# A change to a kernel

A Trainium2 kernel in raw Bass. Each change is traced through the code before it is run; then its result is given, and at the end why.

## The inputs

The reference program's inputs, by name, type and shape:

~~~text
x: float32 [4, 256, 256]
ctx_512: float32 [4, 256, 64]
g_xattn: float32 [1]
g_ffn: float32 [1]
L0_xattn_W0: float32 [8, 64, 32]
L0_xattn_a_self0: float32 [8, 32]
L0_xattn_a_neigh0: float32 [8, 32]
L0_xattn_b0: float32 [8, 32]
L0_xattn_W1: float32 [8, 256, 32]
L0_xattn_a_self1: float32 [8, 32]
L0_xattn_a_neigh1: float32 [8, 32]
L0_xattn_b1: float32 [8, 32]
L0_ffn_router_w: float32 [16, 256]
L0_ffn_router_bias: float32 [16]
L0_ffn_Wu: float32 [16, 256, 128]
L0_ffn_Wg: float32 [16, 256, 128]
L0_ffn_Wd: float32 [16, 128, 256]
L0_ffn_Su: float32 [1, 256, 256]
L0_ffn_Sg: float32 [1, 256, 256]
L0_ffn_Sd: float32 [1, 256, 256]
~~~

## The kernel

This version passes the check below. Parts that the changes do not touch are left out, as marked.

~~~python
from contextlib import ExitStack
import concourse.bass as bass
from concourse import mybir
F32 = mybir.dt.float32
F32R = mybir.dt.float32r
U32 = mybir.dt.uint32
I32 = mybir.dt.int32
ALU = mybir.AluOpType
ACT = mybir.ActivationFunctionType
AX = mybir.AxisListType
P = 128
HEADS, F_OUT = 8, 32
# ... lines 13 to 16 left out
EXPERTS, SHARED = 16, 2
STEPS = EXPERTS + SHARED
PAIRS = HEADS // 2
TOP = 2
HALF = P // 2
X_SLOTS, Y_SLOTS, R_SLOTS, W_SLOTS, W_AHEAD = 7, 4, 8, 5, 2
UNITS = ((0, 0), (1, 0), (2, 0), (3, 0), (0, 1), (1, 1), (2, 1), (3, 1))
MASK_SLOT = {0: 1, 1: 2, 2: 3}
SLOT = {u: k for k, u in enumerate(UNITS)}
GROUPS = 4
def flamingo_block(nc, x, ctx_t, gates, w0, w1, a_self, a_neigh, b0, b1, router_t, router_bias,
                   wu, wg, su, sg, wd, sd, out):
    B, N, D = x.shape
    T = N // P
    C = D // P
# ... lines 32 to 35 left out
    NU = len(UNITS)
# ... lines 37 to 40 left out
    RW = D + 2
    x_rows = nc.dram_tensor("x_rows", [EXPERTS * TOKENS + P, RW], F32)
    y_tok = nc.dram_tensor("y_tok", [Y_SLOTS * P + TOP * TOKENS, D], F32)
    x_view = x.rearrange("g (t p) d -> g p t d", p=P)
    out_view = out.rearrange("g (t p) d -> g p t d", p=P)
    y_view = y_tok[Y_SLOTS * P:Y_SLOTS * P + TOP * TOKENS, :].rearrange("(g p k t) d -> g p (k t d)", g=B, p=P, k=TOP)
    with ExitStack() as ctx:
        def sb(name, shape, dt=F32):
            return ctx.enter_context(nc.sbuf_tensor(name, shape, dt))
        def psum(name, shape):
            return ctx.enter_context(nc.psum_tensor(name, shape, F32))
        def sem(name):
            return ctx.enter_context(nc.semaphore(name))
# ... lines 54 to 56 left out
        earlier = sb("earlier", [P, P], F32R)
        ones = sb("ones", [P, P], F32R)
        seen_f = sb("seen_f", [P, EXPERTS])
# ... lines 60 to 86 left out
        rbias = sb("rbias", [P, EXPERTS])
# ... lines 88 to 120 left out
        n_rstd = sb("n_rstd", [P, B, T])
        n_shift = sb("n_shift", [P, B, T])
        x_hat = sb("x_hat", [P, 2, TOP, T, RW])
        x_t = sb("x_t", [P, B, C, N])
# ... lines 125 to 141 stand in the diff
        n_tiles = sb("n_tiles", [P, EXPERTS])
        cum_e = rows_t[:].rearrange("p (n e) -> p n e", e=EXPERTS)
        cum = sb("cum", [P, EXPERTS])
        whole = sb("whole", [P, EXPERTS])
# ... lines 146 to 150 left out
        last_hat = prob[:].rearrange("p a c n -> p (a c n)")[:, 0:TOP * T * RW].rearrange(
            "p (k t w) -> p k t w", k=TOP, t=T)
        rows_of = [x_hat[:, 0], x_hat[:, 1], x_hat[:, 0], last_hat]
# ... lines 154 to 162 left out
        y_got = [t[:].rearrange("p a c n -> p (a c n)").rearrange("p (g k f) -> p g k f", g=2, k=TOP)[:, i]
                 for t in (prob, mask_t) for i in range(2)]
        ps_edge = [psum(f"ps_edge{i}", [P, 2, N]) for i in range(2)]
        ps_rows = psum("ps_rows", [P, 2, N])
        ps_own = ps_rows[:, 1, 0:1]
        ps_feat = psum("ps_feat", [P, C, HF])
        ps_pv = psum("ps_pv", [P, PAIRS, N])
# ... lines 170 to 176 stand in the diff
        ps_y = [ps_pv[:, 0, :], ps_pv[:, 2, :]]
        x_landed = [sem(f"x{a}_landed") for a in range(B)]
        ctx_landed = [sem(f"ctx{a}_landed") for a in range(B)]
        gates_landed = sem("gates_landed")
# ... lines 181 to 187 left out
        router_const, zeros_ready, zeroed = sem("router_const"), sem("zeros_ready"), sem("zeroed")
# ... lines 189 to 196 left out
        rows_q_ready, t_ps, t_nat_ready = sem("rows_q_ready"), sem("t_ps"), sem("t_nat_ready")
# ... lines 198 to 204 left out
        z_done, elu_act, elu_sum, z_turned, h1_ready = (sem("z_done"), sem("elu_act"), sem("elu_sum"),
                                                        sem("z_turned"), sem("h1_ready"))
        x2_ready, n_var_ready, n_rstd_ready = sem("x2_ready"), sem("n_var_ready"), sem("n_rstd_ready")
        xhat_ready, xhat_turned, xhat_copied = sem("xhat_ready"), sem("xhat_turned"), sem("xhat_copied")
# ... lines 209 to 215 stand in the diff
        table_turned, table_i_ready = sem("table_turned"), sem("table_i_ready")
        up_done, tanh_done, q_done = sem("up_done"), sem("tanh_done"), sem("q_done")
        ug_read, down_done, base_ready = sem("ug_read"), sem("down_done"), sem("base_ready")
        tile_landed = [sem(f"tile_landed{i}") for i in range(X_SLOTS)]
# ... lines 220 to 225 left out
        y_landed = [[sem(f"y_landed{g}_{k}") for k in range(TOP)] for g in range(B)]
# ... lines 227 to 229 left out
        W = B * C * N
        clears = ((EXPERTS * TOKENS + P) * RW + P * W - 1) // (P * W)
        def unit(k):
            return UNITS[k] if 0 <= k < NU else (None, None)
# ... lines 234 to 237 left out
        def _(sp):
# ... lines 239 to 253 left out
            sp.dma_start(rbias[:], router_bias.partition_broadcast(P)).then_inc(router_landed, 16)
            zeros = x_t[:].rearrange("p a c n -> p (a c n)")
            flat = x_rows[:].rearrange("r d -> (r d)")
            def clear(i):
                w = min(W, (EXPERTS * TOKENS + P) * RW // P - i * W)
                sp.dma_start(flat[i * P * W:i * P * W + P * w].rearrange("(p f) -> p f", p=P), zeros[:, 0:w]
# ... lines 260 to 263 left out
            for k, (routed, shared) in enumerate(((wu, su), (wg, sg))):
# ... lines 265 to 270 left out
            def load_tile(j):
                if j % 4 == 0:
                    x_of[0] = [nc.values_load_multi_w_load_instructions(
                        table_i[0:1, 1, i * TILES + j:i * TILES + j + 4], engines=[mybir.EngineType.SP], min_val=0,
                        max_val=EXPERTS * TOKENS, skip_runtime_bounds_check_because="tables() makes no larger row")[1]
                        for i in range(2)]
                if j == 0:
                    for a in range(B):
                        sp.wait_ge(scattered[a], 16 * TOP * T)
# ... lines 280 to 300 left out
        def _(pool):
            steps = [0]
            def link(ins):
                ins.then_inc(pool_step, 1)
                steps[0] += 1
                pool.wait_ge(pool_step, steps[0])
# ... lines 307 to 312 left out
            pool.memset(ones[:].bitcast(F32), 1.0).then_inc(const_ready, 1)
# ... lines 314 to 330 left out
            def mask_scale(a):
                pool.wait_ge(x_landed[a], 16)
                if a:
                    pool.wait_ge(x_max_ready, a)
                    pool.wait_ge(mask_ready, a)
                    for t in range(T):
                        pool.tensor_scalar(x_less[:, t], x_res[:, a, t], x_max[:, a, t:t + 1], None, ALU.subtract)
                pool.wait_ge(m_var_ready, a + 1)
                link(pool.tensor_tensor(m_rstd[:, a], m_var[:, a], minus_half[:], ALU.pow))
                pool.tensor_scalar(m_scale[:, a], m_rstd[:, a], MASK_SCALE, None, ALU.mult
                                   ).then_inc(m_scale_ready, 1)
            def rows_split(k):
# ... lines 343 to 345 left out
                pool.tensor_tensor(rows_r[:, k % 2], rows_q[:], rows_h[:].bitcast(F32), ALU.subtract
                                   ).then_inc(rows_r_ready, 1)
            def scale_features(k):
# ... lines 349 to 351 left out
                if i == 1:
                    pool.wait_ge(gat_landed[1], 64)
                    link(pool.tensor_tensor(feat_raw[:], feat_raw[:],
                                            b1_bc[:].unsqueeze(1).to_broadcast([P, C, HF]), ALU.add))
# ... lines 356 to 359 left out
                pool.tensor_tensor(feat[:, k % 2, :, :, 0:F_OUT], raw,
                                   weight.to_broadcast([P, C, HEADS, F_OUT]), ALU.mult
                                   ).then_inc(feat_ready, 1)
            def norm_rstd(a):
# ... lines 364 to 367 left out
                link(pool.tensor_tensor(n_rstd[:, a], n_var[:, a], minus_half[:], ALU.pow))
                for t in range(T):
                    last = pool.tensor_scalar(n_shift[:, a, t:t + 1], meanvar[:, t, 0:1], n_rstd[:, a, t:t + 1],
                                              -1.0, ALU.mult, ALU.mult)
                last.then_inc(n_rstd_ready, 1)
            def name_rows(a):
                if a == 2:
                    pool.wait_ge(scattered[0], 16 * TOP * T)
                if a == B - 1:
                    pool.wait_ge(pv_done, PAIRS * NU)
                pool.iota(rows_of[a][:, :, :, D], pattern=[[T, TOP], [1, T]], base=Y_SLOTS * P + a * TOP * N,
                          channel_multiplier=TOP * T, allow_small_or_imprecise_dtypes=True).then_inc(rows_named, 1)
            def router_constants():
                pool.affine_select(out=earlier_f, in_=earlier_f, compare_op=ALU.is_gt, fill=0.0, base=0,
                                   pattern=[[1, P]], channel_multiplier=-1).then_inc(router_const, 1)
                pool.affine_select(out=upto[:], in_=upto[:], compare_op=ALU.is_ge, fill=0.0, base=0,
                                   pattern=[[1, EXPERTS], [-1, EXPERTS]], channel_multiplier=0
                                   ).then_inc(router_const, 1)
                for tile, pattern, base, along in (
                        (seen_f, [[TOKENS // P, EXPERTS]], 0, 0), (fills, [[TOKENS, EXPERTS], [HALF, TOKENS // HALF]], 0, 0),
                        (tile_no, [[0, 1]], 0, 1), (tile_row, [[0, 1]], 0, HALF), (spare, [[P, Y_SLOTS]], 0, 1)):
                    pool.iota(tile[:], pattern=pattern, base=base, channel_multiplier=along,
                              allow_small_or_imprecise_dtypes=True).then_inc(router_const, 1)
# ... lines 391 to 397 stand in the diff
                pool.wait_ge(weighed_ready, a + 1)
                pool.wait_ge(rows_named, a + 1)
                if a == 0:
                    pool.wait_ge(zeroed, 16 * clears)
                for t in ts:
                    for k in range(TOP):
                        pool.indirect_dma_start(
                            x_rows[:], bass.IndirectOffsetOnAxis(pos[:, a, k, t:t + 1], 0), rows_of[a][:, k, t, :], None
# ... lines 406 to 419 left out
            for k in range(NU):
                if graph_after(k - 2, 1) is not None:
                    norm_rstd(graph_after(k - 2, 1))
                if k + 1 < NU:
# ... lines 424 to 426 left out
                if k + 1 < NU:
# ... lines 428 to 441 left out
        def _(act):
            def row_exps(k):
# ... lines 444 to 446 left out
                act.activation(t_over[:], ps_own, ACT.Relu, bias=row_max[:, 0:1]).then_inc(row_terms, 1)
                act.activation(own[:], ps_own, ACT.Copy, scale=of_s[:, 0:1]).then_inc(row_terms, 1)
                act.wait_ge(row_terms, 3 * k + 1)
                act.activation(top[:], row_max[:], ACT.Identity, bias=t_over[:, 0:1], scale=SLOPE / (1.0 - SLOPE)
                               ).then_inc(row_terms, 1)
                act.wait_ge(row_terms, 3 * k + 3)
                act.activation(t_bias[:], top[:], ACT.Identity, bias=own[:, 0:1], scale=of_top[:, 0:1]
                               ).then_inc(t_bias_ready, 1)
                act.wait_ge(t_bias_ready, k + 1)
                act.activation(rows_t[:], ps_rows[:, 0], ACT.Relu, bias=t_bias[:, 0:1], scale=t_scale[:, 0:1]
# ... lines 457 to 461 left out
                act.activation(rows_q[:], rows_t[:], ACT.Exp, bias=t_room[:, 0:1], scale=-1.0
                               ).then_inc(rows_q_ready, 1)
                act.wait_ge(rows_q_ready, k + 1)
# ... lines 465 to 470 left out
            def evict_t(k):
# ... lines 472 to 475 left out
                act.activation(t_nat[:, k % 2].rearrange("p c j h -> p (c j h)"),
                               ps_nat[:, 1, 0:C * 3 * HEADS], ACT.Copy).then_inc(t_nat_ready, 1)
# ... lines 478 to 483 left out
            def elu(k):
# ... lines 485 to 490 left out
                act.activation(att[:], z[:], ACT.Exp).then_inc(elu_exp, 1)
                act.wait_ge(elu_exp, k + 1)
                act.activation(z[:], z[:], ACT.Relu).then_inc(elu_act, 1)
            def last_elu():
                act.wait_ge(x2_ready, B - 1)
                for t in range(T):
                    act.wait_ge(half_z, t + 1)
# ... lines 498 to 503 stand in the diff
                    act.wait_ge(feat_ps, SLOT[(a - 2, 1)] + 1)
                act.activation(h1_t[:, a % 2].rearrange("p c n -> p (c n)"), ps_mix, ACT.Copy, bias=-1.0
                               ).then_inc(h1_ready, 1)
            def mask_exp(a):
# ... lines 508 to 510 left out
                for t in range(T):
                    last = act.activation(mask[:, t], x_less[:, t], ACT.Exp, scale=m_scale[:, a, t:t + 1])
                last.then_inc(mask_ready, 1)
            def take_gate(a):
                act.wait_ge(m_scale_ready, a + 1)
                act.activation(x_res[:, a].rearrange("p t d -> p (t d)"), x_res[:, a].rearrange("p t d -> p (t d)"),
                               ACT.Identity, bias=less_gate[:, 0:1]).then_inc(xg_ready, 1)
# ... lines 518 to 521 left out
            def evict_hat(a):
                act.wait_ge(xhat_turned, a + 1)
                if a == 0:
                    act.wait_ge(zeroed, 16 * clears)
                act.activation(x_t[:, a].rearrange("p c n -> p (c n)"), ps_mix, ACT.Copy
                               ).then_inc(x_t_ready, 1)
            def hat(a):
                act.wait_ge(n_rstd_ready, a + 1)
                if a == 2:
                    act.wait_ge(scattered[0], 16 * TOP * T)
                for t in range(T):
                    last = act.activation(rows_of[a][:, 0, t, 0:D], x_res[:, a, t], ACT.Identity,
                                          bias=n_shift[:, a, t:t + 1], scale=n_rstd[:, a, t:t + 1])
                last.then_inc(xhat_ready, 1)
            def copy_hat(a):
                act.wait_ge(xhat_ready, a + 1)
# ... lines 538 to 545 stand in the diff
                    evict_h1(graph_after(k - 2, 0))
                if h == 1 and 0 <= before < NU:
                    evict_pv(before, 1)
                if h == 1 and 0 <= after < NU:
# ... lines 550 to 555 left out
                if h == 5 and 0 <= before < NU:
                    elu(before)
                if h == 5 and 0 <= after < NU:
# ... lines 559 to 561 left out
                if h == 6 and 0 <= after < NU:
                    evict_features(after)
                if h == 7 and 0 <= k < NU:
                    evict_pv(k, 0)
            def gate_tanh(s):
                act.wait_ge(up_done, s + 1)
                if s >= 2:
                    act.wait_ge(ug_read, s - 1)
                act.activation(th[:, s % 2], ps_edge[s % 2][:, 0, :], ACT.Tanh, scale=0.5).then_inc(tanh_done, 1)
# ... lines 571 to 604 left out
            for k in range(NU - 2):
                for h in range(HEADS):
                    task(k, h)
            k = NU - 2
# ... lines 609 to 615 left out
            evict_hat(0)
# ... lines 617 to 619 left out
            hat(1)
            elu(k)
            evict_hat(1)
            copy_hat(1)
# ... lines 624 to 634 stand in the diff
            evict_hat(3)
            copy_hat(3)
            route_exp(3)
            for s in range(2, BEGUN):
                gate_tanh(s)
# ... lines 640 to 649 left out
            for s in range(BEGUN, SHARED_STEPS):
                gate_tanh(s)
# ... lines 652 to 656 left out
        def _(dve):
            marks = [0, 0]
            def mark(ins):
                ins.then_inc(dve_step, 1)
                marks[0] += 1
            def settle():
                dve.wait_ge(dve_step, marks[0])
            def link(ins):
                mark(ins)
                settle()
            def row_masks():
                dve.wait_ge(const_ready, 8)
                mark(dve.tensor_reduce(kind[:], pick[:], AX.X, ALU.add))
                mark(dve.tensor_tensor(of_head[:], pick[:, 3, :], pick[:, 4, :], ALU.add))
                mark(dve.memset(t_room[:], ROOM))
                settle()
                mark(dve.tensor_copy(sel_row[:], of_head[:].unsqueeze(2).to_broadcast([P, HEADS, P])))
                mark(dve.tensor_tensor(of_own[:], kind[:, 3:4], kind[:, 4:5], ALU.add))
                mark(dve.tensor_tensor(of_top[:], kind[:, 1:2], kind[:, 2:3], ALU.add))
                mark(dve.tensor_tensor(of_s[:], kind[:, 0:1], kind[:, 1:2], ALU.subtract))
                mark(dve.scalar_tensor_tensor(t_scale[:], kind[:, 1:2], -1.0 / (1.0 - SLOPE), kind[:, 0:1],
                                              ALU.mult, ALU.add))
                settle()
                mark(dve.tensor_tensor(of_s[:], of_s[:], of_own[:], ALU.add))
                link(dve.tensor_tensor(t_scale[:], t_scale[:], of_own[:], ALU.subtract))
                dve.scalar_tensor_tensor(t_scale[:], kind[:, 2:3], -SLOPE / (1.0 - SLOPE), t_scale[:],
                                         ALU.mult, ALU.add).then_inc(masks_ready, 1)
            def gat_weights(i, sides=(0, 1)):
                K, c = w_raw[i].shape[0], w_raw[i].shape[1]
                if i == 0:
                    K = F_IN
                if 0 in sides:
                    if i == 1:
                        mark(dve.memset(w_rows[i][:], 0.0))
                    dve.wait_ge(gat_landed[i], 64)
                if i == 0:
                    both = w_raw[0][0:K].to_broadcast([K, 2, HF])
                    link(dve.tensor_tensor(w_prod[0:K], both, a_all[0:K, 0:2, :], ALU.mult))
                    link(dve.tensor_reduce(w_score[0:K], w_prod[0:K].rearrange("p c (h o) -> p c h o", h=HEADS),
                                           AX.X, ALU.add))
                prod = w_prod[0:K, 0:c, :]
                for side in sides:
                    a = a_bc[i][side]
                    if i == 1:
                        link(dve.tensor_tensor(prod, w_raw[i][0:K],
                                               a[0:K, :].unsqueeze(1).to_broadcast([K, c, HF]), ALU.mult))
                        link(dve.tensor_reduce(w_score[0:K, 0:c], prod.rearrange("p c (h o) -> p c h o", h=HEADS),
                                               AX.X, ALU.add))
                    for cc in range(c):
                        to = w_rows[i][0:K, cc, :].rearrange("p (g q) -> p g q", g=GROUPS)[:, :, 8 * side:8 * side + 8]
                        of = w_score[0:K, side if i == 0 else cc, :].rearrange("p (v g) -> p g v", v=2)
                        last = dve.tensor_scalar(to.rearrange("p g (v r) -> p g v r", v=2),
                                                 of.unsqueeze(3).to_broadcast([K, GROUPS, 2, 4]),
                                                 1.0 - SLOPE, None, ALU.mult)
                        if side == 0 or cc < c - 1:
                            mark(last)
                if 1 in sides:
                    last.then_inc(gat_ready, 1)
            def moments(src, of_var, ready):
                for t in range(T):
                    mark(dve.bn_stats(stats[:, t, :], src[:, t, :]))
# ... lines 718 to 721 left out
                dve.scalar_tensor_tensor(of_var, meanvar[:, :, 1], EPS, meanvar[:, :, 1], ALU.add, ALU.max).then_inc(ready, 1)
            def mask_stats(a):
# ... lines 724 to 728 left out
                else:
                    dve.tensor_reduce(x_max[:, a], x_res[:, a], AX.X, ALU.max).then_inc(x_max_ready, 1)
                moments(x_res[:, a], m_var[:, a], m_var_ready)
            def row_maxima(k):
# ... lines 733 to 735 left out
                dve.tensor_reduce(row_max[:], ps_rows[:, 0], AX.X, ALU.max).then_inc(row_max_ready, 1)
# ... lines 737 to 742 left out
            def edge(k, h):
# ... lines 744 to 751 left out
                for c in range(C):
                    last = dve.scalar_tensor_tensor(prob[:, n % 4, c, :], ps_edge[n // 2 % 2][:, h % 2, :],
                                                    t_nat[:, k % 2, c, 0, h:h + 1], mask_t[:, a, c, :],
                                                    ALU.max, ALU.mult)
                last.then_inc(p_done, 1)
            def normalise(k):
                dve.wait_ge(pv_turned, k + 1)
                pv = ps_nat[:].rearrange("p t (h o) -> p t h o", h=HEADS)
                link(dve.reciprocal(inv_sum[:].unsqueeze(3), pv[:, :, :, F_OUT:HO]))
                if k:
                    dve.wait_ge(elu_sum, k)
                dve.tensor_tensor(z[:].rearrange("p t (h o) -> p t h o", h=HEADS), pv[:, :, :, 0:F_OUT],
                                  inv_sum[:].unsqueeze(3).to_broadcast([P, T, HEADS, F_OUT]), ALU.mult
                                  ).then_inc(z_done, 1)
            def add_elu(k):
                a, i = UNITS[k]
                dve.wait_ge(elu_act, k + 1)
                dve.scalar_tensor_tensor(att[:], att[:], 1.0, z[:], ALU.min, ALU.add).then_inc(elu_sum, 1)
                if i == 1:
                    dve.wait_ge(elu_sum, k + 1)
                    dve.wait_ge(xg_ready, a + 1)
                    dve.scalar_tensor_tensor(x_res[:, a], att[:], gate[:, 0:1], x_res[:, a],
                                             ALU.mult, ALU.add).then_inc(x2_ready, 1)
            def last_normalise():
                dve.wait_ge(pv_turned, NU)
                pv = ps_nat[:].rearrange("p t (h o) -> p t h o", h=HEADS)
                link(dve.reciprocal(inv_sum[:].unsqueeze(3), pv[:, :, :, F_OUT:HO]))
                dve.wait_ge(elu_sum, NU - 1)
                for t in range(T):
                    last = dve.tensor_tensor(z[:, t].rearrange("p (h o) -> p h o", h=HEADS), pv[:, t, :, 0:F_OUT],
                                             inv_sum[:, t].unsqueeze(2).to_broadcast([P, HEADS, F_OUT]), ALU.mult)
                    last.then_inc(half_z, 1)
            def last_sums():
# ... lines 785 to 787 left out
                for t in range(T):
                    dve.wait_ge(half_elu, t + 1)
                    link(dve.scalar_tensor_tensor(att[:, t], att[:, t], 1.0, z[:, t], ALU.min, ALU.add))
                    dve.scalar_tensor_tensor(x_res[:, a, t], att[:, t], gate[:, 0:1], x_res[:, a, t],
                                             ALU.mult, ALU.add).then_inc(half_sum, 1)
                    dve.wait_ge(half_sum, t + 1)
                    mark(dve.bn_stats(stats[:, t, :], x_res[:, a, t, :]))
                settle()
                for t in range(T):
                    mark(dve.bn_aggr(meanvar[:, t, :], stats[:, t, :]))
                settle()
                dve.scalar_tensor_tensor(n_var[:, a], meanvar[:, :, 1], EPS, meanvar[:, :, 1], ALU.add, ALU.max
                                         ).then_inc(n_var_ready, 1)
            def last_hat():
                a = B - 1
                dve.wait_ge(n_rstd_ready, a + 1)
                dve.wait_ge(pv_done, PAIRS * NU)
                for t in range(T):
                    last = dve.tensor_scalar(rows_of[a][:, 0, t, 0:D], x_res[:, a, t], meanvar[:, t, 0:1],
                                             n_rstd[:, a, t:t + 1], ALU.subtract, ALU.mult)
                last.then_inc(xhat_ready, 1)
            def norm_stats(a):
                dve.wait_ge(x2_ready, a + 1)
                if a:
                    dve.wait_ge(n_rstd_ready, a)
                moments(x_res[:, a], n_var[:, a], n_var_ready)
            def top_two_in(a):
# ... lines 815 to 826 stand in the diff
                for t in range(T):
# ... lines 828 to 855 stand in the diff
                link(dve.reciprocal(r_inv[:], r_sum[:]))
                dve.scalar_tensor_tensor(rows_of[a][:, :, :, D + 1], r_top[:], half_gate[:, 0:1],
                                         r_inv[:].unsqueeze(1).to_broadcast([P, TOP, T]), ALU.mult, ALU.mult
# ... lines 859 to 873 stand in the diff
                link(dve.tensor_tensor(cum_e, upto[:],
                                       n_tiles[:].unsqueeze(1).to_broadcast([P, EXPERTS, EXPERTS]), ALU.mult))
                link(dve.tensor_reduce(cum[:], cum_e, AX.X, ALU.add))
                link(dve.tensor_scalar(whole[:], cum[:], tile_no[:, 0:1], None, ALU.is_le))
                mark(dve.tensor_reduce(table[:, 0:1], whole[:], AX.X, ALU.add))
                link(dve.tensor_tensor(past[:], whole[:], n_tiles[:], ALU.mult))
                link(dve.tensor_reduce(n_past[:], past[:], AX.X, ALU.add))
                link(dve.scalar_tensor_tensor(off_row[:], n_past[:], -float(HALF), tile_row[:], ALU.mult, ALU.add))
                link(dve.scalar_tensor_tensor(table[:, 1:2], table[:, 0:1], float(TOKENS), off_row[:],
                                              ALU.mult, ALU.add))
                mark(dve.tensor_scalar(table[:, 1:2], table[:, 1:2], float(EXPERTS * TOKENS), None, ALU.min))
                dve.tensor_scalar(table[:, 0:1], table[:, 0:1], float(EXPERTS - 1), None, ALU.min
                                  ).then_inc(table_ready, 1)
            def whole_tables():
                dve.wait_ge(table_turned, 1)
                dve.tensor_copy(table_i[:], ps_route[0:1, 0:2 * P].rearrange("p (k q) -> p k q", k=2)[:, :, 0:2 * TILES]
                                ).then_inc(table_i_ready, 1)
            def task(k, h):
                before, after = k - 1, k + 1
                if h == 0 and 0 <= after < NU:
# ... lines 894 to 898 left out
                if h == 4 and 0 <= before < NU:
                    normalise(before)
                if h == 6 and 0 <= before < NU:
                    add_elu(before)
                if h == 6 and 0 <= after < NU:
                    feature_weights(after)
            def shared_step(s):
                u, gt = ps_edge[s % 2][:, 0, :], ps_edge[s % 2][:, 1, :]
                dve.wait_ge(tanh_done, s + 1)
                dve.scalar_tensor_tensor(hid[:, s % 2], th[:, s % 2], 1.0, u, ALU.add, ALU.mult).then_inc(q_done, 1)
# ... lines 909 to 911 left out
                dve.scalar_tensor_tensor(hid_out[:, s % 2], hid[:, s % 2], half_gate[:, 0:1], gt, ALU.mult, ALU.mult
                                         ).then_inc(ug_read, 1)
            def base(g, ts=range(T)):
                dve.wait_ge(down_done, SHARED * (g + 1))
                at = slice(ts[0], ts[-1] + 1)
                dve.tensor_tensor(x_res[:, g, at], ps_acc[g % 2][:, at], x_res[:, g, at], ALU.add).then_inc(base_ready, 1)
# ... lines 918 to 922 left out
            def pick_weights(j, e):
                if j >= W_SLOTS:
                    dve.wait_ge(y_done, j - W_SLOTS + 1)
                mark(dve.tensor_copy(up_now[:, j % W_SLOTS].rearrange("p k f -> p (k f)"),
                                     up_w[:, bass.ds(e, 1), :, :].rearrange("p s k f -> p (s k f)")))
                settle()
                dve.tensor_copy(down_now[:, j % W_SLOTS], down_w[:, bass.ds(e, 1), :].rearrange("p s d -> p (s d)")
                                ).then_inc(picked, 1)
            def tile_hid(j):
                u, gt = ps_edge[j % 2][:, 0, 0:P], ps_edge[j % 2][:, 0, P:2 * P]
                dve.wait_ge(th_done, j + 1)
                dve.scalar_tensor_tensor(hid_r[:, j % 2], th_r[:, j % 2], 1.0, u, ALU.add, ALU.mult
# ... lines 935 to 938 left out
                dve.tensor_tensor(h_r[:, j % 2], hid_r[:, j % 2], gt, ALU.mult).then_inc(h_done, 1)
            def bring(g, k, ts=range(T)):
# ... lines 941 to 943 left out
                else:
                    settle()
                at = slice(ts[0], ts[-1] + 1)
                got = y_got[g][:, k].rearrange("p (t d) -> p t d", t=T)
                last = dve.tensor_tensor(x_res[:, g, at], got[:, at], x_res[:, g, at], ALU.add)
                if k == 0:
                    mark(last)
                else:
                    last.then_inc(rows_out, 1)
            def last_half():
                dve.wait_ge(added, 1)
                dve.tensor_tensor(x_res[:, B - 1, T - 1], ps_acc[1][:, T - 1], x_res[:, B - 1, T - 1], ALU.add
                                  ).then_inc(rows_out, 1)
            dve.memset(xc_t[F_IN:F_IN + 1], 1.0).then_inc(const_ready, 1)
            mark(dve.memset(w_rows[0][:], 0.0))
# ... lines 959 to 966 left out
            for k in range(NU - 2):
# ... lines 968 to 970 left out
            k = NU - 2
# ... lines 972 to 982 left out
            k = NU - 1
# ... lines 984 to 1003 left out
            weigh(1)
            positions(1)
            last_normalise()
# ... lines 1007 to 1015 stand in the diff
            top_two_in(3)
            top_two(3)
# ... lines 1018 to 1027 stand in the diff
            dve.wait_ge(down_landed, 32)
            dve.wait_ge(table_i_ready, 1)
            of_tile = []
            def load_experts(n):
                of_tile.extend(nc.values_load_multi_w_load_instructions(
                    table_i[0:1, 0, TILES + 8 * n:TILES + 8 * n + 8], engines=[mybir.EngineType.DVE], min_val=0,
                    max_val=EXPERTS - 1,
                    skip_runtime_bounds_check_because="tables() takes the smaller of it and the last expert")[1])
# ... lines 1036 to 1047 left out
            settle()
# ... lines 1049 to 1051 left out
            for k in range(TOP):
                bring(0, k)
            base(B - 1, range(T - 1))
            for g in (1, 2):
                for k in range(TOP):
                    bring(g, k)
            for k in range(TOP):
# ... lines 1059 to 1061 left out
        def _(pe):
            nat_free = [None, None, None]
            def take(bank, sem_of_reader, value):
                if nat_free[bank] is not None:
                    pe.wait_ge(*nat_free[bank])
                nat_free[bank] = (sem_of_reader, value)
            def warm(n, bank=1):
                pe.wait_ge(*nat_free[bank])
                to = ps_feat[:, 0, 0:P] if bank == 2 else ps_nat[:, bank, 0:P]
                for _ in range(n):
                    pe.matmul(to, ident[:], ident[:], start=True, stop=True)
# ... lines 1073 to 1078 left out
            def turn_mask(a):
                pe.wait_ge(mask_ready, a + 1)
                take(0, mask_t_ready, a + 1)
                four_turns(mask, mask_turned)
            def rows(k):
# ... lines 1084 to 1089 left out
                if k:
                    pe.wait_ge(rows_q_ready, k)
                chunks = w_raw[i].shape[1]
                for c in range(chunks):
                    src = xc_t[:, a, :] if i == 0 else h1_t[:, a % 2, c, :]
                    last = pe.matmul(ps_rows[:, 0], w_rows[i][:, c, :], src, start=(c == 0), stop=(c == chunks - 1))
# ... lines 1096 to 1099 left out
            def features(k):
                a, i = UNITS[k]
                take(2, raw_ready, k + 1)
# ... lines 1103 to 1111 left out
            def spread_t(k):
                pe.wait_ge(rows_q_ready, k + 1)
                take(1, t_nat_ready, k + 1)
                W = 3 * HEADS
                for c in range(C):
                    last = pe.matmul(ps_nat[:, 1, c * W:(c + 1) * W], rows_q[:, c * P:(c + 1) * P],
# ... lines 1118 to 1144 left out
            def turn_pv(k):
                for half in range(2):
                    pe.wait_ge(pv_out[half], k + 1)
                reader = (z_done, k + 1) if k < NU - 1 else (half_z, T)
                take(0, *reader)
                take(1, *reader)
                for t in range(T):
                    for j in range(PAIRS):
                        last = pe.transpose(ps_nat[:, t, j * P:(j + 1) * P], pv_t[:, j, t * P:(t + 1) * P], ident[:])
                last.then_inc(pv_turned, 1)
            def turn_z(k, a):
                pe.wait_ge(elu_sum, k + 1)
                take(0, h1_ready, a + 1)
                four_turns(att, z_turned)
            def turn_hat(a):
                pe.wait_ge(xhat_ready, a + 1)
                take(0, x_t_ready, a + 1)
                four_turns(rows_of[a][:, 0], xhat_turned)
            def route(a):
# ... lines 1164 to 1195 stand in the diff
            def task(k, j):
                before, after, later = k - 1, k + 1, k + 2
                if j == 0 and 0 <= before < NU:
                    turn_pv(before)
                if j == 1 and after < NU:
# ... lines 1201 to 1204 left out
                if j == 2 and later < NU:
                    rows(later)
                if j == 3 and graph_after(before, 0) is not None:
                    turn_z(before, graph_after(before, 0))
            def up(s, ks=range(2)):
                g, e = s // SHARED, EXPERTS + s % SHARED
                if BEGUN <= s < BEGUN + 2:
                    pe.wait_ge(h_done, TILES)
                if s >= 2:
                    pe.wait_ge(ug_read, s - 1)
                for k in ks:
                    for c in range(C):
                        last = pe.matmul(ps_edge[s % 2][:, k, :], up_w[:, e, k, c * P:(c + 1) * P],
                                         x_t[:, g, c, :], start=(c == 0), stop=(c == C - 1))
                if ks[-1] == 1:
                    last.then_inc(up_done, 1)
            def down(s):
                g, e = s // SHARED, EXPERTS + s % SHARED
                pe.wait_ge(ug_read, s + 1)
                if s == EARLY:
                    pe.wait_ge(y_ready, TILES)
                for t in range(T):
                    last = pe.matmul(ps_acc[g % 2][:, t, :], hid_out[:, s % 2, t * P:(t + 1) * P], down_w[:, e, :],
                                     start=(s % SHARED == 0 and t == 0), stop=(s % SHARED == SHARED - 1 and (g < B - 1 or t < T - 1)),
                                     skip_group_check=True)
                last.then_inc(down_done, 1)
            def add_results():
                for k in range(TOP):
# ... lines 1233 to 1235 left out
                    last = pe.matmul(ps_acc[1][:, T - 1], ident[:], y_got[B - 1][:, k, (T - 1) * D:T * D],
                                     start=False, stop=(k == TOP - 1), skip_group_check=True)
# ... lines 1238 to 1286 left out
            for k in range(NU - 2):
# ... lines 1288 to 1296 left out
            k = NU - 2
# ... lines 1298 to 1301 left out
            warm(3, 2)
# ... lines 1303 to 1312 left out
            k = NU - 1
            turn_pv(k - 1)
            edges(k, 2)
            weighted(k, 0)
# ... lines 1317 to 1353 stand in the diff
                experts.extend(nc.values_load_multi_w_load_instructions(
                    table_i[0:1, 0, 8 * n:min(8 * n + 8, TILES)], engines=[mybir.EngineType.PE], min_val=0,
                    max_val=EXPERTS - 1,
                    skip_runtime_bounds_check_because="tables() takes the smaller of it and the last expert")[1])
            load_experts(0)
            warm(6)
# ... lines 1360 to 1371 left out
            for s in range(BEGUN, SHARED_STEPS):
                up(s)
            for s in range(EARLY, SHARED_STEPS):
                down(s)
            add_results()
def kernel(**inputs):
# ... lines 1378 to 1383 left out
    def by_row_chunk(w):
        e, d, f = w.shape
        return w.reshape(e, d // p, p, f).transpose(2, 0, 1, 3).reshape(p, e, (d // p) * f)
    def shared_up(w):
        return by_row_chunk(w[0].reshape(w.shape[1], -1, p).transpose(1, 0, 2))
    heads_last = {k: a[k].transpose(1, 0, 2).reshape(a[k].shape[1], -1) for k in ("L0_xattn_W0", "L0_xattn_W1")}
    laid = {
# ... lines 1391 to 1406 left out
        "sd": a["L0_ffn_Sd"][0].reshape(-1, p, a["x"].shape[2]).transpose(1, 0, 2),
# ... lines 1408 to 1410 left out
    for name, v in laid.items():
        v = _np.ascontiguousarray(v)
        arrays[f"in_{name}"] = v
        args.append(nc.dram_tensor(f"in_{name}", v.shape, _mybir.dt.from_np(v.dtype), kind="ExternalInput").ap())
    args.append(nc.dram_tensor("out", a["x"].shape, _mybir.dt.from_np(a["x"].dtype), kind="ExternalOutput").ap())
    flamingo_block(nc, *args)
    return _run(nc, [arrays], core_ids=[0]).results[0]["out"]
~~~

## The check

Each version is built for the chip and then run in the instruction-level simulator with its race detector on. The run must end, and the outputs must be finite and agree with the reference within bounds. A version can fail by a data race, a semaphore race, a deadlock, NaN or inf, wrong values, a read of memory that it has not written, or a refusal by the build. The simulator fills memory that was never written with NaN and refuses most reads of bytes that still belong to an earlier tile. The race detector takes semaphore waits and drains, with what follows from them, as order. Queue order serves between TensorE's matmuls and transposes, except in the row-tile case below; on another engine it does not order a compute instruction's write after an earlier compute instruction's read, whatever the distance. It also counts as data races, when nothing orders them, two engines on one PSUM bank and 32-partition quadrant, reads included; two matmuls from different row tiles of one tiling mode into one bank and quadrant; and two Pool instructions in which different Q7 cores both read or both write the same 16 partitions, the cores being counted from each operand's start partition. A wait on an engine's compute instruction covers its earlier compute instructions. Most reads of SBUF or PSUM bytes last written under another tensor's name are refused, padding included.

## Change 1, to the kernel above

~~~diff
--- before.py
+++ after.py
@@ -125,17 +125,15 @@
         biased = sb("biased", [P, T, EXPERTS])
         top8 = sb("top8", [P, T, 8])
         top_at = sb("top_at", [P, T, 8], U32)
-        logit_max = sb("logit_max", [P, T])
+        less_max = sb("less_max", [P, T])
         r_exp = sb("r_exp", [P, T, EXPERTS])
-        onehot = sb("onehot", [P, B, TOP, T, EXPERTS])
-        both_hot = sb("both_hot", [P, T, EXPERTS], F32R)
-        seen = sb("seen", [P, B + 1, EXPERTS], F32R)
+        onehot = sb("onehot", [P, B, TOP, T, EXPERTS], F32R)
+        ahead = sb("ahead", [P, EXPERTS], F32R)
         weighed = sb("weighed", [P, TOP, T, EXPERTS])
         r_top = sb("r_top", [P, TOP, T])
         r_sum = sb("r_sum", [P, T])
         r_inv = sb("r_inv", [P, T])
         placed = sb("placed", [P, TOP, T, EXPERTS])
-        pos_f = sb("pos_f", [P, B, TOP, T])
         pos = sb("pos", [P, B, TOP, T], U32)
         y_row = sb("y_row", [P, R_SLOTS], U32)
         begun = rows_q[:].rearrange("p (e n) -> p e n", e=EXPERTS)
@@ -170,7 +168,8 @@
         ps_nat = psum("ps_nat", [P, T, 512])
         ps_mix = ps_nat[:, 0, :]
         ps_route = ps_feat[:].rearrange("p c f -> p (c f)")
-        ps_rank = ps_rows[:].rearrange("p c f -> p (c f)")
+        ps_ranks = [ps_rows[:, 0, 0:T * EXPERTS].rearrange("p (t e) -> p t e", t=T)] * (B - 1)
+        ps_ranks.append(ps_nat[:, 1, P:P + (T + 1) * EXPERTS].rearrange("p (t e) -> p t e", t=T + 1))
         ps_acc = [ps_pv[:, T * i:T * (i + 1)] for i in range(2)]
         ps_xt = [ps_nat[:, 0, 0:N].rearrange("p (c q) -> p c q", c=C), ps_nat[:, 1, 0:N].rearrange("p (c q) -> p c q", c=C)]
         ps_ht = [ps_rows[:, 0, 0:P], ps_feat[:, 0, 0:P]]
@@ -209,7 +208,7 @@
         x_t_ready = sem("x_t_ready")
         logits_ready, rexp_in, rexp_out = sem("logits_ready"), sem("rexp_in"), sem("rexp_out")
         rows_named, weighed_ready = sem("rows_named"), sem("weighed_ready")
-        hot_ready, seen_ready = sem("hot_ready"), sem("seen_ready")
+        hot_ready, logits_read = sem("hot_ready"), sem("logits_read")
         ranks_ready, pos_ready = sem("ranks_ready"), sem("pos_ready")
         scattered = [sem(f"scattered{a}") for a in range(B)]
         table_ready = sem("table_ready")
@@ -391,7 +390,7 @@
                 pool.wait_ge(router_const, 1)
                 pool.tensor_copy(earlier[:], earlier_f).then_inc(router_const, 1)
                 pool.wait_ge(router_const, 7)
-                pool.tensor_copy(seen[:, 0], seen_f[:]).then_inc(router_const, 1)
+                pool.tensor_copy(ahead[:], seen_f[:]).then_inc(router_const, 1)
             def scatter(a, ts=range(T)):
                 pool.wait_ge(pos_ready, a + 1)
                 pool.wait_ge(xhat_copied, a + 1)
@@ -498,6 +497,8 @@
                     act.activation(att[:, t], z[:, t], ACT.Exp).then_inc(half_exp, 1)
                     act.wait_ge(half_exp, t + 1)
                     act.activation(z[:, t], z[:, t], ACT.Relu).then_inc(half_elu, 1)
+                    if t == 0:
+                        evict_hat(B - 2)
             def evict_h1(a):
                 act.wait_ge(z_turned, a + 1)
                 if a >= 2:
@@ -538,8 +539,13 @@
                 act.activation(rows_of[a][:, 1, :, 0:D], rows_of[a][:, 0, :, 0:D], ACT.Copy
                                ).then_inc(xhat_copied, 1)
             def route_exp(a):
+                logits = ps_route[:, 0:T * EXPERTS].rearrange("p (t e) -> p t e", t=T)
                 act.wait_ge(rexp_in, a + 1)
-                act.activation(r_exp[:], r_exp[:], ACT.Exp).then_inc(rexp_out, 1)
+                if a:
+                    act.wait_ge(weighed_ready, a)
+                for t in range(T):
+                    last = act.activation(r_exp[:, t], logits[:, t], ACT.Exp, bias=less_max[:, t:t + 1])
+                last.then_inc(rexp_out, 1)
             def task(k, h):
                 before, after = k - 1, k + 1
                 if h == 0 and graph_after(k - 2, 0) is not None:
@@ -624,11 +630,10 @@
             k = NU - 1
             evict_pv(k, 0)
             route_exp(1)
+            gate_tanh(0)
             evict_pv(k, 1)
-            gate_tanh(0)
             hat(2)
             last_elu()
-            evict_hat(2)
             copy_hat(2)
             gate_tanh(1)
             route_exp(2)
@@ -815,12 +820,13 @@
                 logits = ps_route[:, 0:T * EXPERTS].rearrange("p (t e) -> p t e", t=T)
                 dve.wait_ge(logits_ready, a + 1)
                 dve.wait_ge(router_landed, 32)
-                mark(dve.tensor_reduce(logit_max[:], logits, AX.X, ALU.max))
-                link(dve.tensor_tensor(biased[:], logits, rbias[:].unsqueeze(1).to_broadcast([P, T, EXPERTS]),
-                                       ALU.add))
-                dve.tensor_tensor(r_exp[:], logits, logit_max[:].unsqueeze(2).to_broadcast([P, T, EXPERTS]),
-                                  ALU.subtract).then_inc(rexp_in, 1)
+                if a:
+                    dve.wait_ge(rexp_out, a)
+                dve.tensor_reduce(less_max[:], logits, AX.X, ALU.max, negate=True).then_inc(rexp_in, 1)
+                dve.tensor_tensor(biased[:], logits, rbias[:].unsqueeze(1).to_broadcast([P, T, EXPERTS]),
+                                  ALU.add).then_inc(logits_read, 1)
             def top_two(a):
+                dve.wait_ge(logits_read, a + 1)
                 for t in range(T):
                     mark(dve.max(top8[:, t], biased[:, t]))
                 settle()
@@ -828,28 +834,18 @@
                     mark(dve.max_index(top_at[:, t], top8[:, t], biased[:, t]))
                 settle()
             def hot(a):
-                if a == 0:
-                    dve.wait_ge(router_const, 9)
-                else:
-                    dve.wait_ge(seen_ready, a)
-                link(dve.tensor_tensor(
+                dve.tensor_tensor(
                     onehot[:, a], expert_id[:].unsqueeze(1).unsqueeze(1).to_broadcast([P, TOP, T, EXPERTS]),
                     top_at[:, :, 0:TOP].rearrange("p t k -> p k t").unsqueeze(3).to_broadcast(
-                        [P, TOP, T, EXPERTS]), ALU.is_equal))
-                if a:
-                    dve.wait_ge(ranks_ready, a)
-                dve.tensor_tensor(both_hot[:], onehot[:, a, 0], onehot[:, a, 1], ALU.add).then_inc(hot_ready, 1)
-                dve.wait_ge(hot_ready, a + 1)
-                link(dve.tensor_tensor(seen[:, a + 1], seen[:, a].bitcast(F32), both_hot[:, 0].bitcast(F32), ALU.add))
-                dve.tensor_tensor(seen[:, a + 1], seen[:, a + 1].bitcast(F32), both_hot[:, 1].bitcast(F32), ALU.add
-                                  ).then_inc(seen_ready, 1)
+                        [P, TOP, T, EXPERTS]), ALU.is_equal).then_inc(hot_ready, 1)
             def weigh(a):
                 dve.wait_ge(rexp_out, a + 1)
                 if a == 2:
                     dve.wait_ge(scattered[0], 16 * TOP * T)
                 if a == B - 1:
                     dve.wait_ge(pv_done, PAIRS * NU)
-                link(dve.tensor_tensor(weighed[:], onehot[:, a],
+                dve.wait_ge(hot_ready, a + 1)
+                link(dve.tensor_tensor(weighed[:], onehot[:, a].bitcast(F32),
                                        r_exp[:].unsqueeze(1).to_broadcast([P, TOP, T, EXPERTS]), ALU.mult))
                 link(dve.tensor_reduce(r_top[:], weighed[:], AX.X, ALU.add))
                 link(dve.tensor_tensor(r_sum[:], r_top[:, 0], r_top[:, 1], ALU.add))
@@ -859,15 +855,13 @@
                                          ).then_inc(weighed_ready, 1)
             def positions(a):
                 dve.wait_ge(ranks_ready, a + 1)
-                ranks = ps_rank[:, 0:T * EXPERTS].rearrange("p (t e) -> p t e", t=T)
-                link(dve.tensor_tensor(placed[:], onehot[:, a],
-                                       ranks.unsqueeze(1).to_broadcast([P, TOP, T, EXPERTS]), ALU.mult))
-                link(dve.tensor_reduce(pos_f[:, a], placed[:], AX.X, ALU.add))
-                settle()
-                dve.tensor_copy(pos[:, a], pos_f[:, a]).then_inc(pos_ready, 1)
+                link(dve.tensor_tensor(placed[:], onehot[:, a].bitcast(F32),
+                                       ps_ranks[a][:, 0:T].unsqueeze(1).to_broadcast([P, TOP, T, EXPERTS]), ALU.mult))
+                with nc.allow_low_precision("a row's number is whole and fits"):
+                    dve.tensor_reduce(pos[:, a], placed[:], AX.X, ALU.add).then_inc(pos_ready, 1)
             def tables():
                 F = TOKENS // HALF
-                counts = ps_rank[:, T * EXPERTS:(T + 1) * EXPERTS]
+                counts = ps_ranks[B - 1][:, T]
                 link(dve.tensor_tensor(begun, counts.unsqueeze(2).to_broadcast([P, EXPERTS, F]),
                                        fills[:], ALU.is_gt))
                 link(dve.tensor_reduce(n_tiles[:], begun, AX.X, ALU.add))
@@ -1007,9 +1001,9 @@
             shared_step(0)
             last_sums()
             top_two_in(2)
-            last_hat()
             top_two(2)
             hot(2)
+            last_hat()
             weigh(2)
             positions(2)
             shared_step(1)
@@ -1018,10 +1012,10 @@
             hot(3)
             weigh(3)
             positions(3)
+            tables()
             shared_step(2)
-            tables()
+            whole_tables()
             shared_step(3)
-            whole_tables()
             base(0)
             shared_step(4)
             dve.wait_ge(up_landed, 64)
@@ -1164,32 +1158,51 @@
                 if a == 0:
                     pe.wait_ge(router_landed, 32)
                 pe.wait_ge(x_t_ready, a + 1)
-                take(2, rexp_in, a + 1)
+                take(2, logits_read, a + 1)
+                if a:
+                    pe.wait_ge(rexp_out, a)
                 for t in range(T):
                     for c in range(C):
                         last = pe.matmul(ps_route[:, t * EXPERTS:(t + 1) * EXPERTS], x_t[:, a, c, t * P:(t + 1) * P],
                                          rt_raw[:, c, :], start=(c == 0), stop=(c == C - 1))
                 last.then_inc(logits_ready, 1)
+            def prior(a, of, begins=True):
+                to = ps_ranks[a]
+                W = to.shape[1]
+                if begins:
+                    if a == 0:
+                        pe.wait_ge(rows_q_ready, NU)
+                        pe.wait_ge(router_const, 9)
+                    elif a < B - 1:
+                        pe.wait_ge(pos_ready, a)
+                    else:
+                        take(1, table_ready, 1)
+                    pe.matmul(to, ones[:], ahead[:].unsqueeze(1).to_broadcast([P, W, EXPERTS]), start=True, stop=False,
+                              skip_group_check=True)
+                for g in of:
+                    pe.wait_ge(hot_ready, g + 1)
+                    for k in range(TOP):
+                        for t in range(T):
+                            pe.matmul(to, ones[:], onehot[:, g, k, t].unsqueeze(1).to_broadcast([P, W, EXPERTS]),
+                                      start=False, stop=False, skip_group_check=True)
             def ranks(a):
+                to = ps_ranks[a]
+                W = to.shape[1]
                 pe.wait_ge(hot_ready, a + 1)
-                if a:
-                    pe.wait_ge(seen_ready, a)
-                    pe.wait_ge(pos_ready, a)
-                else:
-                    pe.wait_ge(rows_q_ready, NU)
-                for t in range(T):
-                    todo = [(earlier, both_hot[:, t]), (ones, seen[:, a])] + [(ones, both_hot[:, s]) for s in range(t)]
-                    for j, (w, m) in enumerate(todo):
-                        last = pe.matmul(ps_rank[:, t * EXPERTS:(t + 1) * EXPERTS], w[:], m,
-                                         start=(j == 0), stop=(j == len(todo) - 1))
-                if a == B - 1:
-                    pe.wait_ge(seen_ready, B)
-                    last = pe.matmul(ps_rank[:, T * EXPERTS:(T + 1) * EXPERTS], ones[:], seen[:, B], start=True,
-                                     stop=True)
+                for k in range(TOP):
+                    pe.matmul(to[:, 0], earlier[:], onehot[:, a, k, 0], start=False, stop=False, skip_group_check=True)
+                    pe.matmul(to[:, 1:W], ones[:], onehot[:, a, k, 0].unsqueeze(1).to_broadcast([P, W - 1, EXPERTS]),
+                              start=False, stop=False, skip_group_check=True)
+                    last = pe.matmul(to[:, 1], earlier[:], onehot[:, a, k, 1], start=False, stop=(k == TOP - 1),
+                                     skip_group_check=True)
+                    if a == B - 1:
+                        last = pe.matmul(to[:, T], ones[:], onehot[:, a, k, 1], start=False, stop=(k == TOP - 1),
+                                         skip_group_check=True)
                 last.then_inc(ranks_ready, 1)
             def turn_table():
                 pe.wait_ge(table_ready, 1)
                 take(2, table_i_ready, 1)
+                pe.wait_ge(rexp_out, B)
                 for k in range(2):
                     last = pe.matmul(ps_route[0:1, k * P:(k + 1) * P], table[:, k:k + 1], ident[:], start=True, stop=True)
                 last.then_inc(table_turned, 1)
@@ -1317,37 +1330,42 @@
             turn_hat(1)
             edges(k, 3)
             weighted(k, 1)
+            prior(0, ())
             ranks(0)
             route(1)
             warm(4)
             weighted(k, 2)
             pe.wait_ge(up_landed, 64)
             up(0)
-            warm(6)
+            prior(1, (0,))
+            warm(2)
             ranks(1)
             weighted(k, 3)
             up(1, (0,))
             turn_pv(k)
             up(1, (1,))
+            prior(2, (0, 1))
             turn_hat(2)
-            warm(1)
+            warm(3)
             route(2)
             pe.wait_ge(down_landed, 32)
             down(0)
-            up(2)
+            prior(3, (0, 1))
+            up(2, (0,))
             ranks(2)
+            prior(3, (2,), False)
             turn_hat(3)
-            warm(2)
+            up(2, (1,))
             route(3)
             down(1)
+            ranks(3)
+            pe.wait_ge(ranks_ready, B)
             up(3)
-            ranks(3)
-            warm(5)
+            turn_table()
             down(2)
             up(4)
-            turn_table()
+            down(3)
             up(5)
-            down(3)
             pe.wait_ge(table_i_ready, 1)
             experts = []
             def load_experts(n):
~~~

### Trace

1. The hunks in order.
 - Buffers: `logit_max` becomes `less_max`. `onehot` becomes F32R. `both_hot`, `seen` and `pos_f` go, and `ahead` comes.
 - PSUM: `ps_rank` becomes `ps_ranks`, with a = 0..2 in `ps_rows[:, 0, 0:32]` and a = 3 in `ps_nat[:, 1, 128:176]`.
 - Semaphores: `seen_ready` goes, `logits_read` comes.
 - Pool: copies `seen_f` to `ahead`.
 - ACT: `evict_hat(2)` moves inside `last_elu`. `route_exp` reads `ps_route` in PSUM with bias `less_max`. `gate_tanh(0)` goes before `evict_pv(k, 1)`.
 - DVE: `top_two_in` is a negated reduce plus a biased add. `hot` is one instruction. `positions` reduces straight to U32. `last_hat`, `tables` and `whole_tables` move.
 - PE: `route` and `turn_table` gain waits on `rexp_out`. `prior` is new, `ranks` is rewritten, and the tail order changes.

2. Arithmetic of the ranks, with T = 2 and 16 experts. `prior` opens with `ones` times `ahead` over W columns of 16 and start=True, which sets the bits of all W*16 columns. It then adds `ones` times each earlier one-hot. `ranks` adds `earlier`·hot(t0) to column 0, `ones`·hot(t0) to 1..W-1 and `earlier`·hot(t1) to 1. For a = 3 it also adds `ones`·hot(t1) to column 2. Column 0 is the prefix of tile 0, column 1 is all of tile 0 plus the prefix of tile 1, and column 2 is the totals. For a = 3, `prior(3, (0, 1))` and `prior(3, (2,), False)` cover graphs 0..2 once each. The values match the removed `seen` recurrence.

3. Does another start=True clear the bits of an open group? Between `prior(3)` and `ranks(3)` PE runs `up(2)` (ps_edge), `ranks(2)` (ps_rows), `turn_hat(3)` (through `take(0, ...)`, bank 0 of `ps_nat`), `route(3)` (ps_feat) and `down(1)` (ps_pv). None is `ps_nat` bank 1. The `warm(3)`, which writes bank 1, stands before `prior(3)`, and the next, `warm(6)`, waits `table_ready` through `nat_free[1]`. Between `prior(2)` and `ranks(2)` nothing printed writes `ps_rows`. This closes.

4. Who frees the rank banks? `prior(1)` waits `pos_ready` 1 and `prior(2)` waits 2, which are the DVE reads of the earlier ranks. `prior(0)` waits `rows_q_ready` NU. `prior(3)` waits `half_z` 2 by `take(1, table_ready, 1)`, the last reader of bank 1 after `turn_pv(k)`. For a = 3, is `placed` rewritten before the reduce of positions(2) has read it? `weigh(3)` waits `hot_ready` 4, a later DVE instruction, and that wait covers the reduce.

5. Could the new order deadlock?
 - `evict_hat(2)` inside `last_elu` waits `xhat_turned` 3. That needs PE `turn_hat(2)`, hence `xhat_ready` 3 (ACT `hat(2)`, issued earlier) and `half_z` 2. DVE `last_normalise` gives `half_z` 2 without needing `half_elu`.
 - PE also passes `prior(2)` first: `pos_ready` 2 and `hot_ready` 2 are issued on DVE before `last_normalise`.
 - `gate_tanh(0)` needs `up(0)`, which PE issues before `weighted(k, 3)` and which needs no result of `evict_pv(k, 1)`.
 - `ranks(3)` needs `hot(3)`, after `shared_step(1)`, which needs `up(1)`: already issued. `route(3)` needs `rexp_out` 3, and `route_exp(2)` needs `weighed_ready` 2: given.
 - `whole_tables` needs `turn_table`, whose `up(3)` in front waits `ug_read` 2, while DVE has passed `shared_step(1)`.
 No cycle appears. The place of `route_exp(0)` is left out.

6. Legality. `tensor_reduce` into U32 is wrapped in `allow_low_precision`. The PSUM operands are 4-byte and read by DVE or ACT. `onehot` is written and read under one name, with `bitcast(F32)` on DVE. `ahead` is written under `router_const`, and `prior(0)` waits for 9. Nothing here is refused on the printed lines.

7. DVE reuse. `hot(a)` has no mark, but `weigh(a)` waits `hot_ready` a+1 before the next `top_two` rewrites `top_at`. `less_max` is rewritten after `rexp_out` a. `biased` is read after `logits_read` a+1. `r_exp` is rewritten by ACT after `weighed_ready` a. These close.

8. Now the logits bank. `ps_route` is a view of `ps_feat` [P, C, HF], with C = 2 and HF = 256 (8 heads of 32): 512 fp32 values, one 2 KiB bank on all four quadrants. DVE issues
 `dve.tensor_reduce(less_max[:], logits, AX.X, ALU.max, negate=True).then_inc(rexp_in, 1)`
 and next
 `dve.tensor_tensor(biased[:], logits, rbias..., ALU.add).then_inc(logits_read, 1)`.
 ACT does
 `act.wait_ge(rexp_in, a + 1)`, for a > 0 `act.wait_ge(weighed_ready, a)`, then
 `act.activation(r_exp[:, t], logits[:, t], ACT.Exp, bias=less_max[:, t:t + 1])`.
 Is the DVE add ordered with the ACT reads?

9. Trip a = 0: `rexp_in` reaches 1 when the reduce completes. ACT may then read `ps_feat`, and DVE starts its add on the same bank. ACT has no wait on `logits_read`, and DVE none on `rexp_out` 1 before the add. Trip a = 1: DVE waits `rexp_out` 1 before the reduce and ACT waits `weighed_ready` 1, both about graph 0. The add of graph 1 is unordered with `route_exp(1)`. Trip a = 3 is the same with 3 in the waits. `rexp_in` sits on the reduce, so a wait on it covers only the reduce and what came before, not the add behind it.

10. Do two reads matter? The Trainium skill's PSUM page says that two different engines on one bank and 32-partition quadrant at once collide, a ScalarE read with a VectorE read included, and return wrong data. The check also counts reads. The removed code had only DVE read the logits: ACT worked on `r_exp` in SBUF, so this pair is new. PE's waits on `logits_read` and `rexp_out` order only PE's writes against each reader, not the readers against each other.

11. Weighing. The arithmetic, the group bits, the bank hand-overs and the printed wait graph hold. The unordered ACT and DVE reads of the `ps_feat` bank occur for every graph, first at a = 0, on every schedule as a missing order. They come earlier than anything else that could fail. The forecast is a data race by PSUM bank conflict between `route_exp(0)` and the `biased` add.

Verdict before the run: it fails with a data race (chance of passing: 5 in 100).

### Result

The version failed with a data race.

~~~text
PsumBankConflict: PSUM bank conflict (core 0): Activation READ(ps_feat) and the earlier DVE READ(ps_feat) both use PSUM bank 3, partitions 0-31, and nothing orders them: the earlier instruction is DVE instruction #219 and engine Activation is only synchronized with DVE instructions through #218.
Prior Instruction I-1944 : DVE TensorTensor out=[dt.float32@biased_set:[[32, 128], [1, 32]]] in=[dt.float32@ps_feat_set:[[512, 128], [1, 32]], dt.float32@rbias_set:[[16, 128], [0, 2], [1, 16]]] op=AluOpType.add  update:S[logits_read]++1
Current Instruction I-1142 : ACT Activation wait:S[rexp_in]>=1 out=[dt.float32@r_exp_set:[[32, 128], [1, 16]]] in=[dt.float32@ps_feat_set:[[512, 128], [1, 16]], dt.float32@less_max_set:[[2, 128], [1, 1]], 1, 0] func=ActivationFunctionType.Exp 
~~~

## Trying a fix

Step 9 found this. The message's DVE #219 is the `biased` add; Activation, through `rexp_in` >= 1, is synchronized only through #218, the reduce into `less_max`. `route_exp` must instead wait for `logits_read` a + 1, which covers both DVE reads of `ps_feat`.

~~~diff
--- before.py
+++ after.py
@@ -541,5 +541,5 @@
             def route_exp(a):
                 logits = ps_route[:, 0:T * EXPERTS].rearrange("p (t e) -> p t e", t=T)
-                act.wait_ge(rexp_in, a + 1)
+                act.wait_ge(logits_read, a + 1)
                 if a:
                     act.wait_ge(weighed_ready, a)
~~~

`logits_read` sits on the add, behind the reduce in the DVE queue, so one wait covers both reads and `less_max`. The next graph's add follows `rexp_out`, so the other direction is ordered for every a. The add waits for nothing beyond the reduce, so no cycle appears. The remaining risk is a second fault that this one hid: `nat_free[2]` now names `logits_read`, and a left-out `warm` on bank 2 might follow `route(0)` without `rexp_out`. Chance of passing: 85 in 100.

The patched version passed the check.

The run confirms that waiting on `logits_read` orders the `biased` add before the ACT reads; it was not run on a chip. The patch cures the fault and adds no order beyond that. The forecast's `warm` risk guessed at left-out lines, and no fault from it showed. No printed line waits on `rexp_in` any more; no other place needed mending for the check to pass.

## Why change 1 failed

The deciding rule is that two engines on one PSUM bank and quadrant conflict, reads included. The check's text states it, and the Trainium skill's PSUM page agrees. In the earlier kernel ACT exponentiated `r_exp` in SBUF, and DVE alone read the logits. On a chip the results could be wrong whenever the reads overlap: that page records a collision error and wrong data for a ScalarE read against a VectorE read.

On a chip. This version is not run there.

The trace in hindsight. The forecast of the trace was right. Steps 8 to 10 decided it, and they hold. Step 5 noted that the place of `route_exp(0)` is left out; for a = 1 to 3 the missing order does not depend on it. The pass of the patched version settles, for the simulator, the open doubts on deadlock, operand legality, rank values and the PSUM bits of steps 2 to 7. It settles nothing of these on a chip.

To carry over. When a change makes a second engine access a PSUM bank and 32-partition quadrant that another engine also uses, check that waits order every such pair of accesses one way or the other, reads included. A wait on the instruction that produces an operand does not cover a later access by the same engine.
